# A change to a kernel

A Trainium2 kernel in raw Bass. Each change is traced through the code before it is run; then its result is given, and at the end why.

## The inputs

The reference program's inputs, by name, type and shape:

~~~text
x: float32 [32, 64, 128]
ctx_1024: float32 [32, 1601, 128]
mask_BxS2_bk0: bool [32, 1601]
L0_xattn_ln_x_g: float32 [128]
L0_xattn_ln_x_b: float32 [128]
L0_xattn_ln_l_g: float32 [128]
L0_xattn_ln_l_b: float32 [128]
L0_xattn_Wq: float32 [128, 1024]
L0_xattn_Wkv: float32 [128, 2048]
L0_xattn_Wout: float32 [1024, 128]
L0_xattn_ln_o_g: float32 [128]
L0_xattn_ln_o_b: float32 [128]
L0_attn_Wq: float32 [128, 128]
L0_attn_bq: float32 [128]
L0_attn_Wk: float32 [128, 128]
L0_attn_bk: float32 [128]
L0_attn_Wv: float32 [128, 128]
L0_attn_bv: float32 [128]
L0_attn_Wo: float32 [128, 128]
L0_attn_bo: float32 [128]
L0_attn_slopes: float32 [16]
L0_ffn_clip_x: float32 [1]
L0_ffn_clip_down: float32 [1]
L0_ffn_w_gate: float32 [352, 128]
L0_ffn_w_up: float32 [352, 128]
L0_ffn_w_down: float32 [128, 352]
~~~

## The kernel

This version passes the check below. Parts that the changes do not touch are left out, as marked.

~~~python
from contextlib import ExitStack
import numpy as np
import concourse.bass as bass
from concourse import mybir
F32 = mybir.dt.float32
F16 = mybir.dt.float16
BF16 = mybir.dt.bfloat16
U8 = mybir.dt.uint8
I32 = mybir.dt.int32
ALU = mybir.AluOpType
ACT = mybir.ActivationFunctionType
AX = mybir.AxisListType
B, M, N, D, H, E = 32, 64, 1601, 128, 16, 64
HQ = H * M
PAIRS = B // 2
P = 128
HALF = HQ // 2
LAG = 2
RING = 4
SRING = 2
EPS = 1e-5
AH, AE = 16, 8
FF = 352
FC = [(0, 128), (128, 128), (256, 96)]
TOK = B * M
# ... lines 26 to 29 left out
class Plan:
    def __init__(self, first, at):
        self.FIRST, self.KEYS = first, N - first
        self.FULL = self.KEYS // P
# ... lines 34 to 40 stand in the diff
        self.JOB_MAX = self.JOB_THI + self.GROUPS
        self.JOB_TLO = self.JOB_MAX + 8 * self.PARTS
        self.JOB_MT = self.JOB_TLO + self.GROUPS
# ... lines 44 to 51 stand in the diff
        return [j for j, step in enumerate(self.at["Q"]) if step == t]
    def max_jobs(self, t):
        j0 = self.JOB_MAX + sum(u for w, u in self.at["MAX"].items() if w < t)
        return range(j0, j0 + self.at["MAX"].get(t, 0))
WHOLE = Plan(0, dict(
    STATS={0: (0, 5), 1: (5, 9), 2: (9, 13)}, AGGR=3, RSTD=4, XHAT=6, MASK=7,
    XLO={8: (0, 3), 9: (3, 6), 10: (6, 9), 11: (9, 11), 12: (11, 13)}, ONES=13,
# ... lines 59 to 73 stand in the diff
    with es:
        sb = lambda name, shape, dt: es.enter_context(nc.sbuf_tensor(name, shape, dt))
        def happened(value):
            return not isinstance(value, int) or value > 0
        s_a_hi = es.enter_context(nc.semaphore("a_hi"))
        s_amax_ready = es.enter_context(nc.semaphore("amax_ready"))
        s_consts = es.enter_context(nc.semaphore("consts"))
# ... lines 81 to 107 left out
        s_ident = es.enter_context(nc.semaphore("ident"))
# ... lines 109 to 111 left out
        s_in_lat = es.enter_context(nc.semaphore("in_lat"))
# ... lines 113 to 121 left out
        s_jobs_made = es.enter_context(nc.semaphore("jobs_made"))
        s_jobs_taken = es.enter_context(nc.semaphore("jobs_taken"))
        s_kexp_ready = es.enter_context(nc.semaphore("kexp_ready"))
        s_lat_loaded = es.enter_context(nc.semaphore("lat_loaded"))
        s_lat_moments = es.enter_context(nc.semaphore("lat_moments"))
        s_lat_rstd = es.enter_context(nc.semaphore("lat_rstd"))
        s_lat_stored = es.enter_context(nc.semaphore("lat_stored"))
        s_lat_ve = es.enter_context(nc.semaphore("lat_ve"))
        s_lhat_ready = es.enter_context(nc.semaphore("lhat_ready"))
        s_lnT_ready = es.enter_context(nc.semaphore("lnT_ready"))
        s_lt_ready = es.enter_context(nc.semaphore("lt_ready"))
        s_mask32_ready = es.enter_context(nc.semaphore("mask32_ready"))
# ... lines 134 to 155 left out
        s_scores_ready = es.enter_context(nc.semaphore("scores_ready"))
# ... lines 157 to 161 left out
        s_setup_dve = es.enter_context(nc.semaphore("setup_dve"))
        s_setup_made = es.enter_context(nc.semaphore("setup_made"))
# ... lines 164 to 167 left out
        s_smax_ready = es.enter_context(nc.semaphore("smax_ready"))
# ... lines 169 to 171 left out
        s_tsc_shifted = es.enter_context(nc.semaphore("tsc_shifted"))
        s_uc_copied = es.enter_context(nc.semaphore("uc_copied"))
        s_ul_copied = es.enter_context(nc.semaphore("ul_copied"))
        s_un_ready = es.enter_context(nc.semaphore("un_ready"))
        s_up_made = es.enter_context(nc.semaphore("up_made"))
        s_values_done = es.enter_context(nc.semaphore("values_done"))
# ... lines 178 to 192 left out
        s_ctx_loaded = [es.enter_context(nc.semaphore(f"ctx_loaded{k}")) for k in range(2)]
        lnT_dram = nc.dram_tensor("lnT_dram", [2, D, TOK], F16).ap()
        ltT_dram = nc.dram_tensor("ltT_dram", [2, D, TOK], F16).ap()
        lt_dram = nc.dram_tensor("lt_dram", [TOK, 2, D], F16).ap()
        den_dram = nc.dram_tensor("den_dram", [2, HQ], F32).ap()
        raw = sb("raw", [P, 2, WHOLE.CH, D], F32)
        xt_h = sb("xt_h", [P, 2, WHOLE.CH, D], F16)
        xt_l = sb("xt_l", [P, 2, WHOLE.CH, D], F16)
        xtT_h = sb("xtT_h", [P, 2, WHOLE.CH * P], F16)
        xtT_l = sb("xtT_l", [P, 2, WHOLE.CH * P], F16)
        qkc_h = sb("qkc_h", [P, 2, HQ], F16)
        qkc_l = sb("qkc_l", [P, 2, HQ], F16)
        qkl_h = sb("qkl_h", [P, HQ], F16)
        qkl_l = sb("qkl_l", [P, HQ], F16)
        mrow = sb("mrow", [1, HQ], F16)
# ... lines 208 to 210 left out
        maskbias = sb("maskbias", [P, 2, WHOLE.CH], F32)
        p32 = sb("p32", [P, RING, HALF], F32)
        p_h = sb("p_h", [P, RING, HALF], F16)
# ... lines 214 to 220 stand in the diff
        rstd = sb("rstd", [P, WHOLE.CH], F32)
        a_h = sb("a_h", [P, 2, H, D], F16)
        a_l = sb("a_l", [P, 2, H, D], F16)
        b_w = sb("b_w", [P, 2, H, D], F32)
# ... lines 225 to 241 left out
        fold_map = words(8192, 4, D)
        wout_sb = words(10240, 8, D)
        lat = words(11264, PAIRS, D)
# ... lines 245 to 251 stand in the diff
        fwd = words(11520, FF)
        diag = words(11872, D)
        lnT_all = x2_all[:, :, :].rearrange("p a b -> p (a b)").bitcast(F16).rearrange("p (a b) -> p a b", a=2)
# ... lines 255 to 258 left out
        un = words(6144, 2, H, 2 * M)
        kexp = words(10240, 2, AH, M)
        tsc = words(12288, AH, M)
# ... lines 262 to 273 left out
        onesrow = sb("onesrow", [1, WHOLE.CH * P], F16)
        nhalf = sb("nhalf", [P, PAIRS], F32)
        epsrow = sb("epsrow", [P, PAIRS], F32)
        zrow = sb("zrow", [P, 1], F32)
        magic = sb("magic", [P, 1], F32)
        rows = {k: sb(f"row_{k}", [P, D], F32) for k in ("go", "bo", "abo", "abv")}
# ... lines 280 to 288 left out
        early = sb("early", [P, 2], F32)
# ... lines 290 to 315 left out
        sst = sb("sst", [P, PAIRS, 6], F32)
        smv = sb("smv", [P, PAIRS, 2], F32)
        sve = sb("sve", [P, PAIRS], F32)
        srs = sb("srs", [P, PAIRS], F32)
        smax = sb("smax", [P, AH], F32)
        sden = sb("sden", [P, 8, 2], F32)
        cx = sb("cx", [P, D], F32)
# ... lines 323 to 330 stand in the diff
        def setup_done(kind, k):
            q = SETUP.index((kind, k))
            who = LAST[kind]
            return {"act": s_setup_act, "dve": s_setup_dve}[who], sum(LAST[j] == who for j, _ in SETUP[:q + 1])
        def setup_bank(kind, k):
            return bank[SETUP.index((kind, k)) % 8]
        def setup_made(kind, k):
            return SETUP.index((kind, k)) + 1
        def head_of(hg, c):
            return 2 * (4 * (hg // 2) + c) + hg % 2
        def heads_of(t, k):
            cl, hg = divmod(k, 4)
            return t[:, cl, 8 * (hg // 2) + hg % 2:8 * (hg // 2) + 8:2, :]
        by_head = lambda bk: bk[:, :].rearrange("p (h d) -> p h d", h=4)
# ... lines 345 to 353 left out
        def slot_of(plan, k, t):
            return (k * plan.STEPS + t) % RING
# ... lines 356 to 359 left out
        def drain_pairs(plan, tail):
# ... lines 361 to 367 left out
        @block.sync
        def _(sp):
# ... lines 370 to 382 stand in the diff
                sp.wait_ge(s_jobs_taken, n * plan.JOBS + plan.JOBS)
                sp.dma_start(mrow[0:1, :], mT[:, :]).then_inc(s_shift_loaded, 16)
                sp.dma_start(qkc_h[127:128, par, :], mT[:, :]).then_inc(s_shift_loaded, 16)
            def den_rows(b, par):
                sp.wait_ge(s_ul_copied, 2 * b + 2)
                sp.wait_ge(s_uc_copied, 2 * b + 2)
# ... lines 389 to 482 left out
        def _(pool):
# ... lines 484 to 503 left out
            g.memset(onesrow[:, :], 1.0)
            g.memset(xt_l[:, :, :, 127:128], 0.0)
            g.memset(vblk[:, :, :, :], 0.0).then_inc(s_pool_c, 1)
# ... lines 507 to 514 stand in the diff
                pool.wait_ge(s_lat_ve, r + 1)
                g.tensor_tensor(srs[:, :], sve[:, :], nhalf[:, :], ALU.pow).then_inc(s_lat_rstd, 1)
            masked, count = setup_done("mask", WHOLE)
            pool.wait_ge(masked, count)
            def prep(plan, n, par, t):
                at, CH = plan.at, plan.CH
                if t == at["RSTD"]:
                    pool.wait_ge(s_ctx_moments, n + 1)
                    g.tensor_tensor(ve[:, 0:CH], mv[:, 0:CH, 1], epsrow[:, 0:CH], ALU.add).then_inc(s_ctx_ve, 1)
                    pool.wait_ge(s_ctx_ve, n + 1)
                    g.tensor_tensor(rstd[:, 0:CH], ve[:, 0:CH], nhalf[:, 0:CH], ALU.pow).then_inc(s_ctx_rstd, 1)
                if t == at["MASK"]:
                    pool.wait_ge(s_xt_hi_ready, n + 1)
                    g.tensor_copy(xt_h[:, par, 0:CH, 127:128], maskT16[plan][:, bass.ds(n, 1), :].rearrange("p o c -> p c o")).then_inc(s_mask_col, 1)
                    g.tensor_copy(maskbias[:, par, 0:CH], maskT32[plan][:, bass.ds(n, 1), :].rearrange("p o c -> p (o c)")).then_inc(s_maskbias_ready, 1)
# ... lines 530 to 534 left out
                if t == at["ONES"]:
                    pool.wait_ge(s_jobs_made, n * plan.JOBS + plan.JOB_THI + plan.GROUPS)
                    g.tensor_tensor(xt_h[:, par, 0:CH, 127], ones[:, 0:CH], ones[:, 0:CH], ALU.mult).then_inc(s_ones_col, 1)
# ... lines 538 to 544 stand in the diff
                at = plan.at
                if s in (at["P0"], at["P1"]):
                    r = (at["P0"], at["P1"]).index(s)
                    pool.wait_ge(s_moments_a, p * 2 + r + 1)
                    g.tensor_tensor(sve[:, r:r + 1], smv[:, r:r + 1, 1], epsrow[:, 0:1], ALU.add).then_inc(s_ve_a, 1)
                    pool.wait_ge(s_ve_a, p * 2 + r + 1)
                    g.tensor_tensor(srs[:, r:r + 1], sve[:, r:r + 1], nhalf[:, 0:1], ALU.pow).then_inc(s_rstd_a, 1)
                if s in at["KEXP"]:
                    k = at["KEXP"].index(s)
                    pool.wait_ge(s_qk_ready, p + 1)
                    if happened(2 * p):
# ... lines 556 to 564 stand in the diff
                    pool.wait_ge(s_ve_b, p + 1)
                    g.tensor_tensor(srs[:, 2:3], sve[:, 2:3], nhalf[:, 0:1], ALU.pow).then_inc(s_rstd_b, 1)
# ... lines 567 to 588 left out
        def _(act):
# ... lines 590 to 597 left out
            for kind, k in SETUP:
                bk = setup_bank(kind, k)
                if kind in ("wq", "wk", "wv"):
                    act.wait_ge(s_setup_made, setup_made(kind, k))
                    dst = wqT if kind == "wq" else (wkF if kind == "wk" else wvF)[k // 2]
# ... lines 603 to 616 left out
            def late_weights(s):
# ... lines 618 to 620 left out
                if s == LATE["awT"]:
                    act.wait_ge(s_late_made, 1)
                    a.activation(awT[:, :, :].rearrange("p k d -> p (k d)"), abank[0][:, :], ACT.Copy).then_inc(s_late_act, 1)
            def prep(plan, n, par, t):
                for j in plan.query_jobs(t):
                    act.wait_ge(s_jobs_made, n * plan.JOBS + plan.JOB_Q + j + 1)
                    col = slice(HALF * (j % 2), HALF * (j % 2) + HALF)
                    if j < 2:
# ... lines 629 to 649 stand in the diff
                a.activation(p_h[0:r, slot, :], p32[0:r, slot, :], ACT.Copy).then_inc(s_probs_hi_ready, 1)
            def copy_context_part(plan, b, h):
                act.wait_ge(s_values_done, b * plan.STEPS + plan.STEPS - 1 + h)
                if happened(b):
# ... lines 654 to 660 stand in the diff
            def tail(plan, p, s):
                at = plan.at
                if s == at["XHT_OUT"]:
                    act.wait_ge(s_attn_a, p * 3 + 2)
                    a.activation(xhT[:, :], abank[0][:, 0:P], ACT.Copy).then_inc(s_xhT_ready, 1)
                if s == at["QKV_OUT"]:
# ... lines 667 to 670 left out
                    a.activation(kT[:, :], abank[0][:, P:2 * P], ACT.Identity, bias=cols["bk"][:, :]).then_inc(s_qk_ready, 1)
# ... lines 672 to 679 left out
                if s == at["CXT_OUT"]:
                    act.wait_ge(s_attn_b, p * 7 + 6)
                    a.activation(cxT[:, :], abank[1][:, 0:P], ACT.Copy).then_inc(s_cxT_ready, 1)
            def attention(plan):
                for t in range(plan.STEPS):
                    prep(plan, 0, 0, t)
                def body(i, since, last):
                    for s in range(2 * plan.STEPS):
                        k, t = divmod(s, plan.STEPS)
                        b = i * 2 + k
                        probs(plan, i, k, t)
# ... lines 691 to 698 stand in the diff
                        if not since:
                            late_weights(s)
# ... lines 701 to 733 left out
        def _(pe):
            mm = nc.tensor.matmul
# ... lines 736 to 738 left out
            for q, (kind, k) in enumerate(SETUP):
# ... lines 740 to 754 left out
                if kind == "early":
                    pe.wait_ge(s_early_max, 1)
                    op = nc.tensor.transpose(bk[0:1, 0:B], early[0:B, 0:1], ident[0:B, 0:B])
                if kind == "mask":
# ... lines 759 to 766 stand in the diff
                    for c in range(4):
                        op = nc.tensor.transpose(bk[:, c * P:c * P + P], lat[:, 4 * k + c, :], ident[:, :])
                if kind == "ltT":
# ... lines 770 to 772 left out
                if kind in ("A", "B"):
                    cl, hg = divmod(k, 4)
# ... lines 775 to 811 left out
            def job(plan, n, par, j):
                bk, JOBS = jbank[j % 2], plan.JOBS
# ... lines 814 to 816 left out
                if j < plan.JOB_THI:
                    if j == 0:
                        pe.wait_ge(s_lnT_loaded, 16 * n + 16)
                    cl, hf = divmod(j, 2)
                    for h in range(8):
                        col, hh = slice(h * M, h * M + M), 8 * hf + h
# ... lines 823 to 825 left out
                elif j < plan.JOB_MAX or plan.JOB_TLO <= j < plan.JOB_MT:
# ... lines 827 to 832 left out
                    src = xt_h if hi else xt_l
                    c0 = 8 * ((j - plan.JOB_THI) if hi else (j - plan.JOB_TLO))
                    for c in range(c0, min(c0 + 8, plan.CH)):
                        op = nc.tensor.transpose(bk[:, :].bitcast(F16)[:, (c - c0) * P:(c - c0) * P + P], src[:, par, c, :], ident16[:, :])
                elif j < plan.JOB_TLO:
                    hq_tile, part = divmod(j - plan.JOB_MAX, plan.PARTS)
# ... lines 839 to 845 stand in the diff
                    else:
                        rest = plan.KEYS - 512 * part
# ... lines 848 to 852 left out
                op.then_inc(s_jobs_made, 1)
            def prep(plan, n, par, t):
# ... lines 855 to 862 left out
                if t == at["TLO"]:
                    for m in range(plan.GROUPS):
                        job(plan, n, par, plan.JOB_TLO + m)
                if t == at["MT"]:
# ... lines 867 to 909 stand in the diff
                if s in at["PROJ"]:
                    q = at["PROJ"].index(s)
                    if q == 0:
# ... lines 913 to 922 stand in the diff
                    nc.tensor.transpose(abank[0][:, 0:P], xh[:, :], ident[:, :]).then_inc(s_attn_a, 1)
                if s == at["QKV"]:
# ... lines 925 to 931 left out
                if s in at["SC"]:
                    hf = at["SC"].index(s)
# ... lines 934 to 1029 left out
        def _(dve):
            v = nc.vector
            def link(op):
                link.count += 1
# ... lines 1034 to 1044 stand in the diff
            for m, (gain, k) in enumerate((("gx", 0), ("gl", 1), ("gx", 0), ("gl", 1))):
                op = v.tensor_scalar(fold_map[:, m, :], ident[:, :], cols[gain][:, :], fold_col[:, k:k + 1], ALU.mult, ALU.subtract)
            link(op)
# ... lines 1048 to 1081 stand in the diff
                        dve.wait_ge(s_lnT_ready, 2 * k - 2)
                    v.tensor_scalar(lnT32[:, k % 2, :], bk[:, :], cols["gl"][:, :], cols["bl"][:, :], ALU.mult, ALU.add).then_inc(s_setup_dve, 1)
                    dve.wait_ge(s_lnT_ready, 2 * k + 1)
                    op = v.tensor_tensor(lnT_all[:, 1, 512 * k:512 * k + 512], lnT32[:, k % 2, :], lnT_all[:, 0, 512 * k:512 * k + 512], ALU.subtract)
                    op.then_inc(s_lnT_ready, 1)
# ... lines 1087 to 1095 stand in the diff
                link(v.tensor_scalar(tmp, tmp, MAGIC, QMAX, ALU.subtract, ALU.min))
                return v.tensor_scalar(dst, tmp, -QMAX - 1.0, None, ALU.max)
            def late_weights(s):
# ... lines 1099 to 1126 left out
                if s in LATE["fwT"]:
                    k = LATE["fwT"].index(s)
                    dve.wait_ge(s_late_made, 2 + k)
                    v.tensor_copy(fwT[:, k, :], abank[1 - k][:, :].bitcast(BF16)[:, 0:FF]).then_inc(s_late_dve, 1)
                if s == LATE["fwdT"]:
                    dve.wait_ge(s_late_made, 4)
                    v.tensor_copy(fwdT[:, 0:2, :].rearrange("p c d -> p (c d)"), abank[1][:, :].bitcast(BF16)[:, 0:2 * P])
                    v.tensor_copy(fwdT[0:96, 2, :], abank[1][0:96, :].bitcast(BF16)[:, 2 * P:3 * P]).then_inc(s_late_dve, 1)
                if s == LATE["wdrow"]:
                    dve.wait_ge(s_late_made, 5)
                    v.tensor_copy(wdrow[:, :], abank[0][:, 0:D]).then_inc(s_late_dve, 1)
            def prep(plan, n, par, t):
# ... lines 1139 to 1145 stand in the diff
                        v.bn_stats(st[:, c, :], raw[:, par, c, :])
                if t == at["AGGR"]:
                    dve.drain()
# ... lines 1149 to 1151 left out
                if t == at["XHAT"]:
# ... lines 1153 to 1157 left out
                    if happened((n - 1) * plan.STEPS):
                        dve.wait_ge(s_values_done, (n - 1) * plan.STEPS)
                    v.tensor_copy(xt_h[:, par, 0:CH, 0:127], raw[:, par, 0:CH, 0:127]).then_inc(s_xt_hi_ready, 1)
                for j in plan.query_jobs(t):
                    dve.wait_ge(s_jobs_made, n * JOBS + plan.JOB_Q + j + 1)
                    dve.wait_ge(s_qk_hi, 4 * n + j + 1)
                    col = slice(HALF * (j % 2), HALF * (j % 2) + HALF)
                    if j < 2:
                        op = v.scalar_tensor_tensor(qkc_l[:, par, col], jbank[j % 2][:, :], ident[:, 127:128], qkc_h[:, par, col], ALU.add, ALU.subtract)
# ... lines 1167 to 1178 stand in the diff
                    width = 512 if part < plan.PARTS - 1 else plan.KEYS - 512 * part + M
                    v.tensor_reduce(mx[:, hq_tile, part:part + 1], jbank[j % 2][:, 0:width], AX.X, ALU.max).then_inc(s_jobs_taken, 1)
# ... lines 1181 to 1196 stand in the diff
                if t == plan.at["RDEN"]:
                    dve.wait_ge(s_den_col, 32 * b + 32)
                    if happened(b):
# ... lines 1200 to 1217 left out
            def tail(plan, p, s):
# ... lines 1219 to 1238 left out
                if s == at["VBLK"]:
                    v.tensor_tensor(x1b[:, :], x1[:, :], rows["abo"][:, :], ALU.add)
                    dve.wait_ge(s_qk_ready, p + 1)
                    for half in range(2):
                        rws = slice(64 * half, 64 * half + 64)
                        for k in range(2):
                            src = abank[0][rws, (2 + k) * P:(3 + k) * P].rearrange("p (a b e) -> p a b e", b=2, e=AE)[:, :, half, :]
# ... lines 1246 to 1248 left out
                if s in at["ALIBI"]:
                    hf = at["ALIBI"].index(s)
                    dve.wait_ge(s_attn_b, p * 7 + 1 + hf)
                    v.scalar_tensor_tensor(tsc[:, 8 * hf:8 * hf + 8, :], abank[1][:, :].rearrange("p (h k) -> p h k", k=M), AE ** -0.5,
                                           alibi[:, 8 * hf:8 * hf + 8, :], ALU.mult, ALU.add).then_inc(s_self_scores, 1)
# ... lines 1254 to 1259 stand in the diff
                    v.reciprocal(sden[:, :, :].unsqueeze(3), src[:, :, :, AE:AE + 1]).then_inc(s_sden_ready, 1)
                    dve.wait_ge(s_sden_ready, p + 1)
                    v.tensor_tensor(cx[:, :].rearrange("p (a b e) -> p a b e", b=2, e=AE), src[:, :, :, 0:AE],
                                    sden[:, :, :].unsqueeze(3).to_broadcast([P, 8, 2, AE]), ALU.mult).then_inc(s_cx_ready, 1)
                if s == at["X2"]:
                    dve.wait_ge(s_attn_b, p * 7 + 7)
                    v.tensor_tensor(x2[:, :], abank[1][:, 0:D], x1b[:, :], ALU.add).then_inc(s_x2_ready, 1)
# ... lines 1267 to 1365 left out
~~~

## The check

Each version is built for the chip and then run in the instruction-level simulator with its race detector on. The run must end, and the outputs must be finite and agree with the reference within bounds. A version can fail by a data race, a semaphore race, a deadlock, NaN or inf, wrong values, a read of memory that it has not written, or a refusal by the build. The simulator fills memory that was never written with NaN and refuses most reads of bytes that still belong to an earlier tile. The race detector takes semaphore waits and drains, with what follows from them, as order. Queue order serves between TensorE's matmuls and transposes, except in the row-tile case below; on another engine it does not order a compute instruction's write after an earlier compute instruction's read, whatever the distance. It also counts as data races, when nothing orders them, two engines on one PSUM bank and 32-partition quadrant, reads included; two matmuls from different row tiles of one tiling mode into one bank and quadrant; and two Pool instructions in which different Q7 cores both read or both write the same 16 partitions, the cores being counted from each operand's start partition. A wait on an engine's compute instruction covers its earlier compute instructions. Most reads of SBUF or PSUM bytes last written under another tensor's name are refused, padding included.

## Change 1, to the kernel above

~~~diff
--- before.py
+++ after.py
@@ -34,7 +34,13 @@
         self.TAIL = self.KEYS - self.FULL * P
         self.CH = self.FULL + 1
         self.TILES = self.CH + 1
-        self.STEPS = 2 * self.TILES
+        self.PAIRED = self.TAIL <= 64
+        self.CTX_DMAS = 3 if self.PAIRED else 2
+        self.LAT = 1 if self.PAIRED else 2
+        self.steps = []
+        for tile in range(self.TILES):
+            self.steps += [(tile, None)] if self.PAIRED and tile < 2 else [(tile, 0), (tile, 1)]
+        self.STEPS = len(self.steps)
         self.GROUPS = -(-self.CH // 8)
         self.PARTS = self.KEYS // 512 + 1
         self.JOB_Q, self.JOB_THI = 0, 4
@@ -44,8 +50,9 @@
         self.JOBS = self.JOB_MT + 1
         self.at = at
         self.POOL_LO = [t for t in range(self.STEPS) if t not in at["DVE_LO"]]
-    def rows(self, tile):
-        return M if tile == 0 else self.TAIL if tile == 1 else P
+    def rows(self, t):
+        tile, half = self.steps[t]
+        return P if half is None or tile > 1 else (M, self.TAIL)[tile]
     def chunk(self, tile):
         return self.CH - 1 if tile == 1 else tile - 2
     def query_jobs(self, t):
@@ -59,15 +66,15 @@
     Q=[2, 3, 4, 5], THI=8, THI_OUT=9, MAX={**{t: 3 for t in range(11, 21)}, 21: 2}, TLO=22, MT=24,
     DVE_LO=[4, 5, 6, 7], RDEN=8, UN=12,
     PROJ=[14, 15, 16, 17], M0=19, P0=19, X1=21, M1=22, P1=23, XH=24, XHT=25, XHT_OUT=26, QKV=27, QKV_OUT=28,
-    VBLK=29, KEXP=[30, 31], SC=[34, 36], ALIBI=[35, 37], SHIFT=38, EXP=40, PT=[41, 43], PT_OUT=[42, 44],
+    VBLK=29, KEXP=[30, 31], SC=[34, 36], ALIBI=[35, 37], EXP=40, PT=[41, 43], PT_OUT=[42, 44],
     PV=45, CX=47, CXT=48, CXT_OUT=49, WO=50, X2=51, P2=51, XF=53))
 WINDOW = Plan(N - 448, dict(
     STATS={0: (0, 4)}, AGGR=0, RSTD=0, XHAT=1, MASK=1, XLO={2: (0, 4)}, ONES=3,
-    Q=[0, 0, 1, 1], THI=2, THI_OUT=2, MAX={3: 3, 4: 3, 5: 2}, TLO=6, MT=6,
-    DVE_LO=[1, 9], RDEN=5, UN=9,
-    PROJ=[10, 11, 12, 13], M0=14, P0=15, X1=16, M1=16, P1=17, XH=18, XHT=19, XHT_OUT=19, QKV=20, QKV_OUT=20,
-    VBLK=21, KEXP=[21, 22], SC=[24, 26], ALIBI=[25, 27], SHIFT=29, EXP=30, PT=[31, 32], PT_OUT=[31, 32],
-    PV=33, CX=34, CXT=35, CXT_OUT=35, WO=36, X2=37, P2=38, XF=39))
+    Q=[0, 0, 1, 1], THI=2, THI_OUT=2, MAX={3: 3, 4: 3, 5: 2}, TLO=5, MT=5,
+    DVE_LO=[1, 7], RDEN=3, UN=6,
+    PROJ=[7, 8], M0=9, P0=10, X1=11, M1=11, P1=12, XH=13, XHT=14, XHT_OUT=14, QKV=15, QKV_OUT=15,
+    VBLK=16, KEXP=[16, 17], SC=[18, 20], ALIBI=[19, 21], EXP=22, PT=[23, 24], PT_OUT=[23, 24],
+    PV=25, CX=26, CXT=27, CXT_OUT=27, WO=28, X2=29, P2=30, XF=31))
 def program(nc, x, ctx, mask, lnx_g, lnx_b, lnl_g, lnl_b, wq, wkv, wout, lno_g, lno_b,
             a_wq, a_bq, a_wk, a_bk, a_wv, a_bv, a_wo, a_bo, slopes, clip_x, clip_d, w_gate, w_up, w_down, out):
     es = ExitStack()
@@ -214,7 +221,7 @@
         p_l = sb("p_l", [P, RING, HALF], F16)
         lnT = sb("lnT", [P, 2, M], F16)
         ltT = sb("ltT", [P, 2, 2, M], F16)
-        lt = sb("lt", [M, 2, 2, D], F16)
+        lt = sb("lt", [P, 2, 2, D], F16)
         st = sb("st", [P, WHOLE.CH, 6], F32)
         mv = sb("mv", [P, WHOLE.CH, 2], F32)
         ve = sb("ve", [P, WHOLE.CH], F32)
@@ -245,7 +252,7 @@
         lt_hi = words(13312, 1024).bitcast(F16).rearrange("p (a b) -> p a b", a=PAIRS)
         lt_lo = xtT_l[:, :, :].rearrange("p a b -> p (a b)")[:, 0:2048].rearrange("p (a b) -> p a b", a=PAIRS)
         lnT32 = xtT_h[:, :, :].rearrange("p a b -> p (a b)").bitcast(F32)[:, 0:1024].rearrange("p (a b) -> p a b", a=2)
-        mask32 = p32[0:B, :, :].rearrange("p a b -> p (a b)")[:, 0:N]
+        mask32 = p32[0:B, :, :].rearrange("p a b -> p (a b)")[:, 0:N + M]
         mask8 = qkl_l[:, :].bitcast(U8)[0:B, 0:N]
         fw = words(10240, 768).rearrange("p (g c n) -> p g c n", g=2, c=3)
         aw = words(11008, 4, D)
@@ -323,8 +330,8 @@
         cxT = sb("cxT", [P, D], F32)
         bank = [es.enter_context(nc.psum_tensor(f"bank{k}", [P, 512], F32)) for k in range(8)]
         ubank, sbank, jbank, abank = bank[0:2], bank[2:4], bank[4:6], bank[6:8]
-        SETUP = ([("wq", 0), ("wq", 1), ("early", 0)] + [("wk", k) for k in range(4)] + [("wv", k) for k in range(4)]
-                 + [("B", k) for k in range(8)] + [("A", k) for k in range(8)]
+        SETUP = ([("wq", 0), ("wq", 1), ("early", 0)] + [("wk", k) for k in range(4)] + [("A", k) for k in range(8)]
+                 + [("wv", k) for k in range(4)] + [("B", k) for k in range(8)]
                  + [("lnT", k) for k in range(4)] + [("mask", WINDOW), ("mask", WHOLE)] + [("ltT", k) for k in range(4)])
         LAST = {"wq": "act", "wk": "act", "wv": "act", "B": "act", "ltT": "act",
                 "early": "dve", "A": "dve", "mask": "dve", "lnT": "dve"}
@@ -370,13 +377,15 @@
             def load_ctx(plan, b, par):
                 mid = plan.FIRST + plan.FULL * P
                 sp.dma_start(raw[:, par, 0:plan.FULL, :], ctx[bass.ds(b, 1), plan.FIRST:mid, :].rearrange("o (p c) d -> (o p) c d", c=plan.FULL)).then_inc(s_ctx_loaded[par], 16)
-                sp.dma_start(raw[0:plan.TAIL, par, plan.FULL, :], ctx[bass.ds(b, 1), mid:N, :].rearrange("o p d -> (o p) d")).then_inc(s_ctx_loaded[par], 16)
+                for half in range(2 if plan.PAIRED else 1):
+                    sp.dma_start(raw[M * half:M * half + plan.TAIL, par, plan.FULL, :], ctx[bass.ds(b, 1), mid:N, :].rearrange("o p d -> (o p) d")).then_inc(s_ctx_loaded[par], 16)
             def load_queries(n):
                 sp.dma_start(lnT[:, :, :], lnT_dram[:, :, bass.ds(n * M, M)].rearrange("s d q -> d s q")).then_inc(s_lnT_loaded, 16)
             def load_latents(n, par):
                 cols_of = bass.ds(n * M, M)
                 sp.dma_start(ltT[:, par, :, :], ltT_dram[:, :, cols_of].rearrange("s d q -> d s q")).then_inc(s_lat_loaded, 16)
-                sp.dma_start(lt[:, par, :, :], lt_dram[cols_of, :, :]).then_inc(s_lat_loaded, 16)
+                for half in range(2):
+                    sp.dma_start(lt[M * half:M * half + M, par, :, :], lt_dram[cols_of, :, :]).then_inc(s_lat_loaded, 16)
             def load_rows(plan, n, par):
                 sp.wait_ge(s_jobs_made, n * plan.JOBS + plan.JOB_TLO)
                 sp.dma_start(xtT_h[127:128, par, 0:plan.CH * P], onesrow[:, 0:plan.CH * P]).then_inc(s_shift_loaded, 16)
@@ -507,8 +516,8 @@
             for plan in (WHOLE, WINDOW):
                 g.memset(maskT16[plan][:, :, :], 0.0)
                 g.memset(maskT32[plan][:, :, :], 0.0)
-            g.memset(early[:, :], 0.0)
             g.memset(hmax[:, :], 0.0).then_inc(s_consts, 1)
+            pool.wait_ge(s_consts, 1)
             for r in range(2):
                 pool.wait_ge(s_lat_moments, r + 1)
                 g.tensor_tensor(sve[:, :], smv[:, :, 1], epsrow[:, :], ALU.add).then_inc(s_lat_ve, 1)
@@ -538,7 +547,7 @@
             def rest(plan, i, k, t):
                 if t in plan.at["DVE_LO"]:
                     return
-                gg, r, slot = (i * 2 + k) * plan.STEPS + t, plan.rows(t // 2), slot_of(plan, k, t)
+                gg, r, slot = (i * 2 + k) * plan.STEPS + t, plan.rows(t), slot_of(plan, k, t)
                 pool.wait_ge(s_probs_hi_ready, gg + 1)
                 g.tensor_tensor(p_l[0:r, slot, :], p32[0:r, slot, :], p_h[0:r, slot, :], ALU.subtract).then_inc(s_probs_lo_pool, 1)
             def tail(plan, p, s):
@@ -556,9 +565,6 @@
                         pool.wait_ge(s_self_scores, 2 * p)
                     g.tensor_tensor(kexp[:, k, :, :], kT[:, k * M:k * M + M].unsqueeze(1).to_broadcast([P, AH, M]),
                                     blockmask[:, :].unsqueeze(2).to_broadcast([P, AH, M]), ALU.mult).then_inc(s_kexp_ready, 1)
-                if s == at["SHIFT"]:
-                    pool.wait_ge(s_smax_ready, p + 1)
-                    g.tensor_tensor(tsc[:, :, :], tsc[:, :, :], smax[:, :].unsqueeze(2).to_broadcast([P, AH, M]), ALU.subtract).then_inc(s_tsc_shifted, 1)
                 if s == at["P2"]:
                     pool.wait_ge(s_moments_b, p + 1)
                     g.tensor_tensor(sve[:, 2:3], smv[:, 2:3, 1], epsrow[:, 0:1], ALU.add).then_inc(s_ve_b, 1)
@@ -629,21 +635,21 @@
                         a.activation(qkc_h[:, par, col], jbank[j % 2][:, :], ACT.Identity, bias=ident[:, 127:128]).then_inc(s_qk_hi, 1)
                     else:
                         if j == 2 and happened(n):
-                            act.wait_ge(s_scores_ready, (n - 1) * plan.STEPS + 2)
+                            act.wait_ge(s_scores_ready, (n - 1) * plan.STEPS + plan.LAT)
                         a.activation(qkl_h[:, col], jbank[j % 2][:, :], ACT.Copy).then_inc(s_qk_hi, 1)
             def probs(plan, i, k, t):
                 b = i * 2 + k
-                gg, tile, r, slot = b * plan.STEPS + t, t // 2, plan.rows(t // 2), slot_of(plan, k, t)
+                gg, tile, r, slot = b * plan.STEPS + t, plan.steps[t][0], plan.rows(t), slot_of(plan, k, t)
                 act.wait_ge(s_scores_ready, gg + 1)
                 formed, count = rest_done(plan, b, t, RING)
                 if happened(count):
                     act.wait_ge(formed, count)
-                if t == 2:
+                if t == plan.LAT:
                     act.wait_ge(s_maskbias_ready, b + 1)
                 bias = zrow[0:r, :] if tile == 0 else maskbias[0:r, k, plan.chunk(tile):plan.chunk(tile) + 1]
                 a.activation(p32[0:r, slot, :], sbank[t % SRING][0:r, :], ACT.Exp, bias=bias).then_inc(s_probs_ready, 1)
             def heads(plan, i, k, t):
-                gg, r, slot = (i * 2 + k) * plan.STEPS + t, plan.rows(t // 2), slot_of(plan, k, t)
+                gg, r, slot = (i * 2 + k) * plan.STEPS + t, plan.rows(t), slot_of(plan, k, t)
                 act.wait_ge(s_probs_ready, gg + 1)
                 if happened(gg - RING + 1):
                     act.wait_ge(s_values_done, gg - RING + 1)
@@ -654,7 +660,7 @@
                     act.wait_ge(s_un_ready, b)
                 a.activation(u_c[:, HALF * h:HALF * h + HALF], ubank[h][:, :], ACT.Copy).then_inc(s_uc_copied, 1)
             def copy_latents_part(plan, b, k, h):
-                act.wait_ge(s_values_done, b * plan.STEPS + h + 1)
+                act.wait_ge(s_values_done, b * plan.STEPS + min(h + 1, plan.LAT))
                 if happened(b - 1):
                     act.wait_ge(s_un_ready, b - 1)
                 a.activation(u_l[:, k, HALF * h:HALF * h + HALF], ubank[h][:, :], ACT.Copy).then_inc(s_ul_copied, 1)
@@ -691,8 +697,9 @@
                         heads(plan, i, k, t)
                         if t in (LAG - 2, LAG - 1) and (since or k == 1):
                             copy_context_part(plan, b - 1, t - LAG + 2)
-                        if t in (LAG, LAG + 1):
-                            copy_latents_part(plan, b, k, t - LAG)
+                        for h in range(2):
+                            if t == LAG + min(h, plan.LAT - 1):
+                                copy_latents_part(plan, b, k, h)
                         if not (last and k == 1):
                             prep(plan, b + 1, 1 - k, t)
                         background(plan, i, since, s, tail)
@@ -759,8 +766,8 @@
                     pe.wait_ge(s_mask32_ready, 1)
                     mid = k.FIRST + k.FULL * P
                     for c in range(k.CH):
-                        src = mask32[:, k.FIRST + c:mid:k.FULL] if c < k.FULL else mask32[:, mid:N]
-                        n = P if c < k.FULL else k.TAIL
+                        n = P if c < k.FULL or k.PAIRED else k.TAIL
+                        src = mask32[:, k.FIRST + c:mid:k.FULL] if c < k.FULL else mask32[:, mid:mid + n]
                         op = nc.tensor.transpose(bk[0:n, c * B:c * B + B], src, ident[0:B, 0:B])
                 if kind == "lnT":
                     pe.wait_ge(s_lhat_ready, 2)
@@ -839,7 +846,7 @@
                     if j == plan.JOB_MAX:
                         pe.wait_ge(s_qk_hi, 4 * n + 4)
                         pe.wait_ge(s_jobs_taken, n * JOBS + plan.JOB_MAX)
-                        pe.wait_ge(s_lat_loaded, 32 * n + 32)
+                        pe.wait_ge(s_lat_loaded, 48 * n + 48)
                     col = slice(hq_tile * P, hq_tile * P + P)
                     if part < plan.PARTS - 1:
                         op = mm(bk[:, :], qkc_h[:, par, col], xtT_h[:, par, 512 * part:512 * part + 512], start=True, stop=True)
@@ -867,43 +874,52 @@
                     job(plan, n, par, plan.JOB_MT)
             def scores(plan, i, k, t):
                 b = i * 2 + k
-                gg, tile, hf = b * plan.STEPS + t, t // 2, t % 2
-                r, bk = plan.rows(tile), sbank[t % SRING]
+                gg, (tile, half) = b * plan.STEPS + t, plan.steps[t]
+                bk = sbank[t % SRING]
                 if t == 0:
                     pe.wait_ge(s_jobs_taken, b * plan.JOBS + plan.JOBS)
                     pe.wait_ge(s_shift_loaded, 48 * b + 48)
                 if happened(gg - SRING + 1):
                     pe.wait_ge(s_probs_ready, gg - SRING + 1)
-                col = slice(HALF * hf, HALF * hf + HALF)
+                r = M if half is None else plan.rows(t)
+                parts = [(bk[r * hf:r * hf + r, :] if half is None else bk[0:r, :], slice(HALF * hf, HALF * hf + HALF))
+                         for hf in ((0, 1) if half is None else (half,))]
                 if tile == 0:
-                    mm(bk[0:r, :], ltT[:, k, 0, :], qkl_h[:, col], start=True, stop=False)
-                    mm(bk[0:r, :], ltT[:, k, 0, :], qkl_l[:, col], start=False, stop=False)
-                    mm(bk[0:r, :], ltT[:, k, 1, :], qkl_h[:, col], start=False, stop=False)
-                    op = mm(bk[0:r, :], onesrow[0:1, 0:r], mrow[0:1, col], start=False, stop=True)
+                    keys_h, keys_l, q_h, q_l = ltT[:, k, 0, :], ltT[:, k, 1, :], qkl_h, qkl_l
                 else:
                     at = slice(plan.chunk(tile) * P, plan.chunk(tile) * P + r)
-                    mm(bk[0:r, :], xtT_h[:, k, at], qkc_h[:, k, col], start=True, stop=False)
-                    mm(bk[0:r, :], xtT_h[:, k, at], qkc_l[:, k, col], start=False, stop=False)
-                    op = mm(bk[0:r, :], xtT_l[:, k, at], qkc_h[:, k, col], start=False, stop=True)
+                    keys_h, keys_l, q_h, q_l = xtT_h[:, k, at], xtT_l[:, k, at], qkc_h[:, k, :], qkc_l[:, k, :]
+                for dst, col in parts:
+                    op = mm(dst, keys_h, q_h[:, col], start=True, stop=False)
+                for dst, col in parts:
+                    op = mm(dst, keys_h, q_l[:, col], start=False, stop=False)
+                for dst, col in parts:
+                    op = mm(dst, keys_l, q_h[:, col], start=False, stop=tile > 0)
+                if tile == 0:
+                    for dst, col in parts:
+                        op = mm(dst, onesrow[0:1, 0:r], mrow[0:1, col], start=False, stop=True)
                 op.then_inc(s_scores_ready, 1)
             def values(plan, b, k, t):
-                tile, hf = t // 2, t % 2
-                r, slot, bk = plan.rows(tile), slot_of(plan, k, t), ubank[t % 2]
+                tile, half = plan.steps[t]
+                slot = slot_of(plan, k, t)
                 formed, count = rest_done(plan, b, t, 0)
                 pe.wait_ge(formed, count)
-                if tile == 0:
-                    if happened(2 * b - 1 + hf):
-                        pe.wait_ge(s_uc_copied, 2 * b - 1 + hf)
-                    v_h, v_l = lt[:, k, 0, :], lt[:, k, 1, :]
-                else:
-                    c = plan.chunk(tile)
-                    v_h, v_l = xt_h[0:r, k, c, :], xt_l[0:r, k, c, :]
+                halves = (0, 1) if half is None else (half,)
+                if tile == 0 and happened(2 * b - 1 + max(halves)):
+                    pe.wait_ge(s_uc_copied, 2 * b - 1 + max(halves))
                 if tile == 1:
-                    pe.wait_ge(s_ul_copied, 2 * b + hf + 1)
+                    pe.wait_ge(s_ul_copied, 2 * b + max(halves) + 1)
                     pe.wait_ge(s_ones_col, b + 1)
-                mm(bk[:, :], v_h, p_h[0:r, slot, :], start=tile < 2, stop=False)
-                mm(bk[:, :], v_l, p_h[0:r, slot, :], start=False, stop=False)
-                op = mm(bk[:, :], v_h, p_l[0:r, slot, :], start=False, stop=tile in (0, plan.TILES - 1))
+                r = M if half is None else plan.rows(t)
+                parts = [(ubank[hf], slice(r * hf, r * hf + r) if half is None else slice(0, r)) for hf in halves]
+                c = plan.chunk(tile)
+                v_h, v_l = (lt[:, k, 0, :], lt[:, k, 1, :]) if tile == 0 else (xt_h[:, k, c, :], xt_l[:, k, c, :])
+                for bk, at in parts:
+                    mm(bk[:, :], v_h[at, :], p_h[at, slot, :], start=tile < 2, stop=False)
+                for bk, at in parts:
+                    mm(bk[:, :], v_l[at, :], p_h[at, slot, :], start=False, stop=False)
+                for bk, at in parts:
+                    op = mm(bk[:, :], v_h[at, :], p_l[at, slot, :], start=False, stop=tile in (0, plan.TILES - 1))
                 op.then_inc(s_values_done, 1)
             def tail(plan, p, s):
                 at = plan.at
@@ -913,10 +929,11 @@
                         pe.wait_ge(s_un_ready, 2 * p + 2)
                         if happened(p):
                             pe.wait_ge(s_vblk_ready, p)
-                    for m in range(8 * q, 8 * q + 8):
+                    share = 2 * H // len(at["PROJ"])
+                    for m in range(share * q, share * q + share):
                         cl, h = divmod(m, H)
-                        op = mm(abank[0][:, 0:D], un[:, cl, h, :], b_w[:, cl, h, :], start=m == 0, stop=m == 31)
-                    if q == 3:
+                        op = mm(abank[0][:, 0:D], un[:, cl, h, :], b_w[:, cl, h, :], start=m == 0, stop=m == 2 * H - 1)
+                    if s == at["PROJ"][-1]:
                         op.then_inc(s_attn_a, 1)
                 if s == at["XHT"]:
                     pe.wait_ge(s_xh_ready, p + 1)
@@ -1034,11 +1051,25 @@
                 op.then_inc(s_dve_link, 1)
                 dve.wait_ge(s_dve_link, link.count)
             link.count = 0
+            dve.wait_ge(s_in_lat, 16)
+            def lat_moments():
+                for c in range(PAIRS):
+                    op = v.bn_stats(sst[:, c, :], lat[:, c, :])
+                link(op)
+                for c in range(PAIRS):
+                    op = v.bn_aggr(smv[:, c, :], sst[:, c, :])
+                op.then_inc(s_lat_moments, 1)
+            def lat_centred():
+                for c in range(PAIRS):
+                    op = v.tensor_scalar(lat[:, c, :], lat[:, c, :], smv[:, c, 0:1], srs[:, c:c + 1], ALU.subtract, ALU.mult)
+                return op
+            lat_moments()
             dve.wait_ge(s_in_small, 5 * 16)
-            dve.wait_ge(s_consts, 1)
-            v.tensor_copy(mask32[:, :], mask8[:, :]).then_inc(s_mask32_ready, 1)
+            v.tensor_copy(mask32[:, N:N + M], mask8[:, N - M:N])
+            v.tensor_copy(mask32[:, 0:N], mask8[:, :]).then_inc(s_mask32_ready, 1)
             dve.wait_ge(s_mask32_ready, 1)
             v.tensor_reduce(early[0:B, 0:1], mask32[:, 0:WINDOW.FIRST], AX.X, ALU.max).then_inc(s_early_max, 1)
+            dve.wait_ge(s_ident, 1)
             v.tensor_tensor(fold_col[:, 0:1], cols["gx"][:, :], ident[:, 127:128], ALU.mult)
             v.tensor_tensor(fold_col[:, 1:2], cols["gl"][:, :], ident[:, 127:128], ALU.mult)
             link(v.tensor_tensor(fold_col[:, 2:3], cols["bl"][:, :], cols["bx"][:, :], ALU.subtract))
@@ -1048,34 +1079,27 @@
             for m, shift in ((1, fold_col[:, 2:3]), (2, cols["bx"][:, :]), (3, cols["bl"][:, :])):
                 op = v.tensor_copy(fold_map[:, m, 127:128], shift)
             op.then_inc(s_maps_ready, 1)
+            dve.wait_ge(s_lat_rstd, 1)
+            lat_centred().then_inc(s_lhat_ready, 1)
+            dve.wait_ge(s_lhat_ready, 1)
+            lat_moments()
             dve.wait_ge(s_setup_made, setup_made("early", 0))
             link(v.tensor_reduce(early[0:1, 1:2], setup_bank("early", 0)[0:1, 0:B], AX.X, ALU.max))
             link(v.tensor_copy(early_flag[0:1, :], early[0:1, 1:2]))
             v.memset(lt_hi[:, :, 127:128], 1.0).then_inc(s_early_ready, 1)
             v.memset(lt_lo[:, :, 127:128], 0.0).then_inc(s_setup_dve, 1)
-            for r in range(2):
-                if r == 0:
-                    dve.wait_ge(s_in_lat, 16)
-                for c in range(PAIRS):
-                    op = v.bn_stats(sst[:, c, :], lat[:, c, :])
-                link(op)
-                for c in range(PAIRS):
-                    op = v.bn_aggr(smv[:, c, :], sst[:, c, :])
-                op.then_inc(s_lat_moments, 1)
-                dve.wait_ge(s_lat_rstd, r + 1)
-                for c in range(PAIRS):
-                    op = v.tensor_scalar(lat[:, c, :], lat[:, c, :], smv[:, c, 0:1], srs[:, c:c + 1], ALU.subtract, ALU.mult)
-                op.then_inc(s_lhat_ready, 1)
-                dve.wait_ge(s_lhat_ready, r + 1)
+            for k in range(8):
+                dve.wait_ge(s_setup_made, setup_made("A", k))
+                dve.wait_ge(s_a_hi, k + 1)
+                v.tensor_tensor(heads_of(a_l, k), by_head(setup_bank("A", k)), heads_of(a_h, k), ALU.subtract).then_inc(s_setup_dve, 1)
+            dve.wait_ge(s_lat_rstd, 2)
+            lat_centred().then_inc(s_lhat_ready, 1)
+            dve.wait_ge(s_lhat_ready, 2)
             v.tensor_copy(lt_hi[:, :, 0:127], lat[:, :, 0:127]).then_inc(s_lt_ready, 1)
             dve.wait_ge(s_lt_ready, 1)
             v.tensor_tensor(lt_lo[:, :, 0:127], lat[:, :, 0:127], lt_hi[:, :, 0:127], ALU.subtract).then_inc(s_lt_ready, 1)
             for kind, k in SETUP:
                 bk = setup_bank(kind, k)
-                if kind == "A":
-                    dve.wait_ge(s_setup_made, setup_made(kind, k))
-                    dve.wait_ge(s_a_hi, k + 1)
-                    v.tensor_tensor(heads_of(a_l, k), by_head(bk), heads_of(a_h, k), ALU.subtract).then_inc(s_setup_dve, 1)
                 if kind == "lnT":
                     dve.wait_ge(s_setup_made, setup_made(kind, k))
                     if k >= 2:
@@ -1087,9 +1111,10 @@
                 if kind == "mask":
                     dve.wait_ge(s_setup_made, setup_made(kind, k))
                     view = lambda r, c0, c1: bk[0:r, c0 * B:c1 * B].rearrange("p (c b) -> p b c", b=B)
+                    tail = P if k.PAIRED else k.TAIL
                     for dst, neg in ((maskT16[k], NEG16), (maskT32[k], NEG32)):
                         v.tensor_scalar(dst[:, :, 0:k.FULL], view(P, 0, k.FULL), 1.0, -neg, ALU.subtract, ALU.mult)
-                        op = v.tensor_scalar(dst[0:k.TAIL, :, k.FULL:k.CH], view(k.TAIL, k.FULL, k.CH), 1.0, -neg, ALU.subtract, ALU.mult)
+                        op = v.tensor_scalar(dst[0:tail, :, k.FULL:k.CH], view(tail, k.FULL, k.CH), 1.0, -neg, ALU.subtract, ALU.mult)
                     op.then_inc(s_setup_dve, 1)
             def round8(dst, src, inv, rws, tmp):
                 link(v.tensor_scalar(tmp, src, inv, MAGIC, ALU.mult, ALU.add))
@@ -1139,7 +1164,7 @@
                 at, CH, JOBS = plan.at, plan.CH, plan.JOBS
                 if t in at["STATS"]:
                     if t == 0:
-                        dve.wait_ge(s_ctx_loaded[par], ctx_count(n, par))
+                        dve.wait_ge(s_ctx_loaded[par], ctx_count(plan, n, par))
                         if happened(n):
                             dve.wait_ge(s_ctx_rstd, n)
                     for c in range(*at["STATS"][t]):
@@ -1167,12 +1192,6 @@
                     else:
                         op = v.tensor_tensor(qkl_l[:, col], jbank[j % 2][:, :], qkl_h[:, col], ALU.subtract)
                     op.then_inc(s_jobs_taken, 1)
-                if t in (at["THI_OUT"], at["TLO"]):
-                    dst, j0 = (xtT_h, plan.JOB_THI) if t == at["THI_OUT"] else (xtT_l, plan.JOB_TLO)
-                    for m in range(plan.GROUPS):
-                        dve.wait_ge(s_jobs_made, n * JOBS + j0 + m + 1)
-                        n_of = min(8, CH - 8 * m) * P
-                        v.tensor_copy(dst[:, par, 8 * m * P:8 * m * P + n_of], jbank[(j0 + m) % 2][:, :].bitcast(F16)[:, 0:n_of]).then_inc(s_jobs_taken, 1)
                 for j in plan.max_jobs(t):
                     dve.wait_ge(s_jobs_made, n * JOBS + j + 1)
                     hq_tile, part = divmod(j - plan.JOB_MAX, plan.PARTS)
@@ -1181,16 +1200,22 @@
                 if t == max(at["MAX"]):
                     dve.wait_ge(s_jobs_taken, n * JOBS + plan.JOB_TLO)
                     v.tensor_reduce(negm[:, :], mx[:, :, 0:plan.PARTS], AX.X, ALU.max, negate=True).then_inc(s_negm_ready, 1)
+                if t in (at["THI_OUT"], at["TLO"]):
+                    dst, j0 = (xtT_h, plan.JOB_THI) if t == at["THI_OUT"] else (xtT_l, plan.JOB_TLO)
+                    for m in range(plan.GROUPS):
+                        dve.wait_ge(s_jobs_made, n * JOBS + j0 + m + 1)
+                        n_of = min(8, CH - 8 * m) * P
+                        v.tensor_copy(dst[:, par, 8 * m * P:8 * m * P + n_of], jbank[(j0 + m) % 2][:, :].bitcast(F16)[:, 0:n_of]).then_inc(s_jobs_taken, 1)
                 if t == at["MT"]:
                     dve.wait_ge(s_jobs_made, n * JOBS + plan.JOB_MT + 1)
                     if happened(48 * n):
                         dve.wait_ge(s_shift_loaded, 48 * n)
                     v.tensor_copy(mT[:, :], jbank[plan.JOB_MT % 2][0:8, 0:P]).then_inc(s_jobs_taken, 1)
-            def ctx_count(n, par):
-                return (n - par) * 16 + 32
+            def ctx_count(plan, n, par):
+                return (n - par) * 8 * plan.CTX_DMAS + 16 * plan.CTX_DMAS
             def rest(plan, i, k, t):
                 if t in plan.at["DVE_LO"]:
-                    gg, r, slot = (i * 2 + k) * plan.STEPS + t, plan.rows(t // 2), slot_of(plan, k, t)
+                    gg, r, slot = (i * 2 + k) * plan.STEPS + t, plan.rows(t), slot_of(plan, k, t)
                     dve.wait_ge(s_probs_hi_ready, gg + 1)
                     v.tensor_tensor(p_l[0:r, slot, :], p32[0:r, slot, :], p_h[0:r, slot, :], ALU.subtract).then_inc(s_probs_lo_dve, 1)
             def normalise(plan, b, par, t, pair):
@@ -1254,6 +1279,8 @@
                     if hf == 1:
                         dve.wait_ge(s_self_scores, 2 * p + 2)
                         v.tensor_reduce(smax[:, :], tsc[:, :, :], AX.X, ALU.max).then_inc(s_smax_ready, 1)
+                        dve.wait_ge(s_smax_ready, p + 1)
+                        v.tensor_tensor(tsc[:, :, :], tsc[:, :, :], smax[:, :].unsqueeze(2).to_broadcast([P, AH, M]), ALU.subtract).then_inc(s_tsc_shifted, 1)
                 if s == at["CX"]:
                     dve.wait_ge(s_attn_b, p * 7 + 5)
                     src = abank[1][:, 0:8 * 18].rearrange("p (a b e) -> p a b e", b=2, e=AE + 1)
~~~

### Trace

1. Hunks in order.
- `Plan`: adds `PAIRED`, `CTX_DMAS`, `LAT` and `steps`; `rows` now takes a step.
- Schedules: `WHOLE` drops SHIFT; `WINDOW` is compressed.
- `lt` goes to 128 partitions. `mask32` widens to N+M columns of `p32`.
- `SETUP` puts A before wv and B.
- `load_ctx` and `load_latents` gain a DMA each (`s_ctx_loaded`, `s_lat_loaded`).
- Pool loses the `early` memset and SHIFT, and gains a wait on `s_consts`.
- ACT changes its wait counts and the timing of the latent copies.
- PE changes the mask transposes, `scores` and `values` (`sbank`, `ubank`), and PROJ shares.
- DVE reorders setup, moves THI_OUT/TLO after MAX, changes `ctx_count`, and takes SHIFT.

2. Shapes. WHOLE: KEYS 1601, FULL 12, TAIL 65, so it is not paired; CH 13, TILES 14, STEPS 28, LAT 2. WINDOW: FIRST 1153, KEYS 448, FULL 3, TAIL 64, paired; CH 4, TILES 5. Its steps are (0,None), (1,None), (2,0), (2,1), (3,0), (3,1), (4,0), (4,1), so STEPS is 8 and a lap is 16. JOB_MAX is 5, JOB_TLO 13, JOB_MT 14, JOBS 15.

3. Do the paired scores clash in one bank? For t=0, `bk[0:64]` takes columns 0:512 and `bk[64:128]` takes 512:1024. Each `start=True` clears only the quadrants it writes, by the Trainium skill's PSUM page, so the second leaves the first's bits alone. These are different column tiles, not row tiles. The K=1 `mrow` products both sit on row tile 0. At t=1, r=64 reads `xtT_h` columns 384:448, the 64 tail keys. No clash.

4. Do the paired values mix row tiles in one bank? `ubank[0]` takes rows 0:64 and `ubank[1]` rows 64:128, at both t=0 and t=1. Later tiles use K=128, another mode. Operand starts are 0 and 64 on both sides. In WHOLE, tile 0 uses rows 0:64 for both banks. Within one mode no bank sees two row tiles during WINDOW attention.

5. Who writes the upper halves? `raw[64:128, par, 3]` comes from the third DMA, at M*1 = 64 up to 128. `lt[64:128]` comes from the third latent DMA. ACT writes `p32` and `p_h` with r=128 from a fully written `sbank`. The upper mask bias comes from `mask32[:, 1537:1665]`; columns 1601:1665 are copied from `mask8[:, 1537:1601]`, the same keys. The view needs 1665 of 2048 words. The transpose has n=128, and DVE stores with tail=P. The following `s_mask32_ready` increment covers the earlier of the two copies.

6. DMA counts. WINDOW adds 48 per context load. `ctx_count` gives n=0: 48; n=1, par 1: 48; n=2, par 0: 2·24+48 = 96; n=31, par 1: 30·24+48 = 768 = 16·48. WHOLE gives 32, 32, 64. Latents add 48 per batch and PE waits for `48 * n + 48`. The load guards and any initial memset of `raw` are left out.

7. Accumulator hand-over, WINDOW. `values(b,0)` waits for `s_uc_copied` at 2b, which is both context copies of b-1, made by ACT at t=0 and 1. The latent copies wait for values_done 8b+1, and both run at t=2. `values(b,1)` waits for `s_ul_copied` 2b+2. The final context copies wait for 8b+7 and 8b+8, matching (4,0) and (4,1). ACT's copies at t=2 need only values step 0, so no cycle forms there. The `qkl_h` rewrite waits for (n-1)·8+1, the only latent score step.

8. DVE job order. At t=5 WINDOW has MAX jobs 11 and 12, then `negm`, TLO job 13 and MT job 14. The moved block makes DVE take 11, 12, 13, 14. The wait for 15n+13 before `negm` therefore counts exactly the jobs taken so far. WHOLE has THI_OUT=9, MAX 11 to 21, TLO 22, so its order is unchanged.

9. Setup order. Indices: early 2, wk 3-6, A 7-14, wv 15-18, B 19-26, lnT 27-30, masks 31-32, ltT 33-36. DVE increments `s_setup_dve` for early, A0..A7, lnT, mask, the order in which `setup_done` counts. Could Pool and DVE stall? DVE posts moments 1 before waiting for rstd 1, and moments 2 before the A loop; Pool needs only those. `s_maps_ready` is posted before the rstd wait. PE's dependency lines for A and B are left out.

10. Removed `dve.wait_ge(s_consts, 1)`. The reads of `ident` gain `dve.wait_ge(s_ident, 1)`. `hmax` and the `maskT` memsets come before Pool's rstd increment, for which DVE waits, so they are covered. Pool waits for `s_consts` before reading `epsrow` and `nhalf`. Without its memset, `early` is read only at `[0:B, 0:1]` and `[0:1, 1:2]`, both written by DVE first.

11. `smv`, `srs`, `lat` over two rounds. `lat_centred` waits for rstd 1, its increment is awaited before the second `bn_stats`, and Pool rewrites `srs` only after moments 2. The second centring waits for rstd 2. Each rewrite follows a wait past its last reader.

12. SHIFT on DVE. The reduction writes `smax`, `s_smax_ready` p+1 is awaited, then `tsc` is shifted in place. The wait orders both the `smax` read and the rewrite after the reduction's read. The next pair's rewrite of `smax` comes after CX's wait on PE's `s_attn_b`, downstream of the shift. Pool's KEXP still waits for `s_self_scores` 2p.

13. Tail overlap modulo 16. Tail p runs VBLK..XF at 0..15, tail p+1 PROJ..QKV at 7..15. VBLK(p) reads `abank[0]` at 0, before PROJ(p+1) at 7. SC(p) at 2 and 4 precedes QKV_OUT(p+1) at 15. X2(p) at 13 reads `x1b` before VBLK(p+1) rewrites it. PROJ shares are 16 and 16 in WINDOW and 8 four times in WHOLE, the last one incrementing. XF=31 stays inside two laps of 16.

14. Does anything need the old 20-step lap? `late_weights(s)` runs only for s below 16 in the first WINDOW lap, and the `LATE` values are left out. An entry of 16 or more would be skipped. The printed lines show none.

15. Forecast: every printed count and range agrees. The riskiest new access is the `mask32[:, mid:mid + n]` read with the duplicated upper half, closed by the copy into `mask32[:, N:N + M]` before the `s_mask32_ready` increment. The remaining risk lies in the `LATE` steps, the A/B waits and the load guards, all left out. A pass is expected.

Verdict before the run: it passes the check (chance of passing: 71 in 100).

### Result

The version passed the check.

## Why change 1 passed

A near version failed with a data race:

~~~text
RaceCondition: Single-core race (core 0)
READ(epsrow) without proper synchronization with prior op WRITE(epsrow) which is Pool instruction #17, but this READ is only synchronized with Pool instructions through #13.
Prior Instruction I-749 :  PL Memset out=[dt.float32@epsrow_set:[[16, 128], [1, 16]]] mode=Const constant=925353388 
Current Instruction I-760 :  PL TensorTensor wait:S[lat_moments]>=1 out=[dt.float32@sve_set:[[16, 128], [1, 16]]] in=[dt.float32@smv_set+1:[[32, 128], [2, 16]], dt.float32@epsrow_set:[[16, 128], [1, 16]]] op=AluOpType.add  update:S[lat_ve]++1
~~~

From that version to this one:

~~~diff
--- before.py
+++ after.py
@@ -518,4 +518,5 @@
                 g.memset(maskT32[plan][:, :, :], 0.0)
             g.memset(hmax[:, :], 0.0).then_inc(s_consts, 1)
+            pool.wait_ge(s_consts, 1)
             for r in range(2):
                 pool.wait_ge(s_lat_moments, r + 1)
@@ -1192,10 +1193,4 @@
                         op = v.tensor_tensor(qkl_l[:, col], jbank[j % 2][:, :], qkl_h[:, col], ALU.subtract)
                     op.then_inc(s_jobs_taken, 1)
-                if t in (at["THI_OUT"], at["TLO"]):
-                    dst, j0 = (xtT_h, plan.JOB_THI) if t == at["THI_OUT"] else (xtT_l, plan.JOB_TLO)
-                    for m in range(plan.GROUPS):
-                        dve.wait_ge(s_jobs_made, n * JOBS + j0 + m + 1)
-                        n_of = min(8, CH - 8 * m) * P
-                        v.tensor_copy(dst[:, par, 8 * m * P:8 * m * P + n_of], jbank[(j0 + m) % 2][:, :].bitcast(F16)[:, 0:n_of]).then_inc(s_jobs_taken, 1)
                 for j in plan.max_jobs(t):
                     dve.wait_ge(s_jobs_made, n * JOBS + j + 1)
@@ -1206,4 +1201,10 @@
                     dve.wait_ge(s_jobs_taken, n * JOBS + plan.JOB_TLO)
                     v.tensor_reduce(negm[:, :], mx[:, :, 0:plan.PARTS], AX.X, ALU.max, negate=True).then_inc(s_negm_ready, 1)
+                if t in (at["THI_OUT"], at["TLO"]):
+                    dst, j0 = (xtT_h, plan.JOB_THI) if t == at["THI_OUT"] else (xtT_l, plan.JOB_TLO)
+                    for m in range(plan.GROUPS):
+                        dve.wait_ge(s_jobs_made, n * JOBS + j0 + m + 1)
+                        n_of = min(8, CH - 8 * m) * P
+                        v.tensor_copy(dst[:, par, 8 * m * P:8 * m * P + n_of], jbank[(j0 + m) % 2][:, :].bitcast(F16)[:, 0:n_of]).then_inc(s_jobs_taken, 1)
                 if t == at["MT"]:
                     dve.wait_ge(s_jobs_made, n * JOBS + plan.JOB_MT + 1)
~~~

The place most easily broken is Pool's setup read of `epsrow` in `g.tensor_tensor(sve[:, :], smv[:, :, 1], epsrow[:, :], ALU.add)`. Before the change DVE ran `dve.wait_ge(s_consts, 1)` before its first latent moments, so Pool's wait for `s_lat_moments` also implied that its own memsets had completed. The change removes that DVE wait and issues the first `lat_moments()` after only `s_in_lat`. The chain is gone, and `pool.wait_ge(s_consts, 1)` replaces it: `s_consts` is posted by the last memset, `hmax`, and a wait on an engine's compute instruction covers its earlier compute instructions.

The near version lacks that line. Its message names the pair: I-749, the `epsrow` Memset (Pool #17), and I-760, which waits only for `lat_moments` and is synchronized with Pool through #13. The deciding rule comes from the message: Pool's program order did not order the read after the write. The Trainium skill's GPSIMD page supports this only where another Q7 core wrote the partitions; here both operands span the same 128, so it shows no chip hazard for this pair.

The near version also ran the TLO copy before MAX at WINDOW t=5. DVE would have waited for job 13 before taking jobs 11 and 12, likely a deadlock since job 13 shares `jbank[1]` with job 11; not run. The moved block takes 11, 12, 13, 14.

The trace in hindsight. The forecast was right. Step 10 decided it: Pool waits for `s_consts` before reading `epsrow` and `nhalf`. It did not say that the removed DVE wait used to give Pool this order through `s_lat_moments`. Step 8 closed the job order correctly.

Step 7 is false in "need only values step 0": `copy_latents_part` also has `act.wait_ge(s_un_ready, b - 1)`. The other recounted numbers stand.

Steps 6, 9 and 14 rested partly on left-out lines: the load guards, PE's waits for A and B, and the `LATE` values. The pass settles those doubts for the simulator on the path that ran, as well as step 13's overlap of tails.

To carry over. When setup work moves ahead of a wait on constants, check every engine that inherited order through that wait, including the engine that wrote the constants. When two stages come to share a step, check that the consumer takes jobs in the order the producer makes them.
